# A change to a kernel

A Trainium2 kernel in raw Bass. Each change is traced through the code before it is run; then its result is given, and at the end why.

## The inputs

From the reference program:

~~~python
kernel_name = 'mk_dlrm_tower_d1_rec_r8_0c9b43'
~~~

The reference program's inputs, by name, type and shape:

~~~text
dense_ctx: float32 [512, 16]
ids: int32 [512, 32]
tbl_0: float32 [12500, 64]
tbl_1: float32 [12500, 64]
tbl_2: float32 [1250, 64]
tbl_3: float32 [12500, 64]
tbl_4: float32 [1250, 64]
tbl_5: float32 [1250, 64]
tbl_6: float32 [12500, 64]
tbl_7: float32 [1250, 64]
tbl_8: float32 [125000, 64]
tbl_9: float32 [1250, 64]
tbl_10: float32 [1000, 64]
tbl_11: float32 [1000, 64]
tbl_12: float32 [12500, 64]
tbl_13: float32 [1250, 64]
tbl_14: float32 [125000, 64]
tbl_15: float32 [1250, 64]
tbl_16: float32 [125000, 64]
tbl_17: float32 [1000, 64]
tbl_18: float32 [12500, 64]
tbl_19: float32 [12500, 64]
tbl_20: float32 [1250, 64]
tbl_21: float32 [1250, 64]
tbl_22: float32 [1000, 64]
tbl_23: float32 [1250, 64]
tbl_24: float32 [1000, 64]
tbl_25: float32 [1250, 64]
tbl_26: float32 [1250, 64]
tbl_27: float32 [1250, 64]
tbl_28: float32 [1000, 64]
tbl_29: float32 [1000, 64]
tbl_30: float32 [1250, 64]
tbl_31: float32 [1000, 64]
W_top1: float32 [208, 512]
b_top1: float32 [512]
W_top2: float32 [512, 256]
b_top2: float32 [256]
W_top3: float32 [256, 1]
L0_rec_W0: float32 [128, 1024]
L0_rec_b0: float32 [128]
L0_rec_W1: float32 [128, 2048]
L0_rec_b1: float32 [128]
~~~

## The kernel

This version passes the check below. Lines that stand in the diff are not repeated here, as marked.

~~~python
from contextlib import ExitStack
import numpy as np
import concourse.bass as bass
from concourse import mybir
ALU = mybir.AluOpType
ACT = mybir.ActivationFunctionType
AX_X = mybir.AxisListType.X
F32 = mybir.dt.float32
F32R = mybir.dt.float32r
U32 = mybir.dt.uint32
P = 128
F = 32
D = 64
O = 128
H = O // 2
TB = 8
N = TB * D
Q = 4
FQ = F // Q
# ... lines 20 to 36 stand in the diff
        for part in range(2):
            for m in range(FQ):
                row_f[q * 32 + part * FQ + m] = q * FQ + m
    sel0 = np.zeros((P, C0, P), np.float32)
    for k in range(C0):
        for g in range(4):
            for i in range(F):
                shift = 16 if k == 4 else 4 * k + g
                sel0[row_f == (i + shift) % F, k, g * F + i] = 1.0
    sel1 = np.zeros((P, C1 // Q, P), np.float32)
    for c in range(C1 // Q):
        for j in range(2):
            sel1[(row_f >= 0) & (row_f % FQ == 2 * c + j), c, j * H:(j + 1) * H] = 1.0
    both = np.concatenate([sel0, sel1, np.eye(P, dtype=np.float32)[:, None, :]], axis=1)
    return np.ascontiguousarray(both.reshape(P, -1))
def dlrm_tower(nc, dense, ids, tables, Wt1, bt1, Wt2, bt2, Wt3, W0, b0, W1, b1, consts, out):
    B, ND = dense.shape
    TILES = B // TB
    BG = B // P
# ... lines 56 to 79 stand in the diff
        def pb(name, shape):
            return ctx.enter_context(nc.psum_tensor(name, shape, F32))
# ... lines 82 to 90 stand in the diff
        w0s = sb("w0s", [P, 20, F])
        w_hi = sb("w_hi", [P, C0 + C1, P], F32R)
        w_lo = sb("w_lo", [P, C0 + C1, P], F32R)
        b0_sb = sb("b0_sb", [P, 1])
        b1_sb = sb("b1_sb", [P, 1])
# ... lines 96 to 108 stand in the diff
        zA = sb("zA", [P, B])
        zB = sb("zB", [P, B])
        wtA = sb("wtA", [P, M1])
        wtB = sb("wtB", [P, M1])
        wt2 = sb("wt2", [P, K1, M2])
# ... lines 114 to 137 stand in the diff
        dense_t_done = sem("dense_t_done")
        hid_done = sem("hid_done")
        zeroed = sem("zeroed")
        parts_zeroed = sem("parts_zeroed")
        sel_done = sem("sel_done")
        w0s_done = sem("w0s_done")
        w1s_done = sem("w1s_done")
        transposed = sem("transposed")
        w_hi_done = sem("w_hi_done")
        w_lo_done = sem("w_lo_done")
        rem_w_done = sem("rem_w_done")
        dense_done = sem("dense_done")
        x_in = [sem(f"x_in{k}") for k in range(NBUF)]
        spread_done = sem("spread_done")
        mult_done = sem("mult_done")
        hi_done = sem("hi_done")
        pool_lo_done = sem("pool_lo_done")
        dve_lo_done = sem("dve_lo_done")
        prod_done = sem("prod_done")
        out0_read = sem("out0_read")
        out1_read = sem("out1_read")
        sum0_done = sem("sum0_done")
        sum1_done = sem("sum1_done")
        m1_done = sem("m1_done")
        h1_done = sem("h1_done")
        m2_done = sem("m2_done")
        h2_done = sem("h2_done")
        m3_done = sem("m3_done")
# ... lines 166 to 181 stand in the diff
        block = ctx.enter_context(nc.Block())
        @block.sync
        def _(sp):
            sp.dma_start(idx[:, :, :], ids.rearrange("(g p) f -> p g f", p=P)).then_inc(idx_in, 16)
            sp.dma_start(const[:, :, :], consts.rearrange("p (n m) -> p n m", m=P)).then_inc(c_in, 16)
            sp.dma_start(w0, W0).then_inc(w_in, 16)
            sp.dma_start(w1, W1.rearrange("o (h m) -> o h m", m=F)).then_inc(w_in, 16)
            sp.dma_start(b0_sb[:, :], b0.rearrange("(o a) -> o a", a=1)).then_inc(m_in, 16)
            sp.dma_start(b1_sb[:, :], b1.rearrange("(o a) -> o a", a=1)).then_inc(m_in, 16)
            sp.dma_start(dense_sb[:, :, :], dense.rearrange("(g p) n -> p g n", p=P)).then_inc(m_in, 16)
            sp.wait_ge(zeroed, 2)
            sp.dma_start(wtA[0:ND, :], Wt1[3 * H:3 * H + ND, :]).then_inc(m_in, 16)
            sp.dma_start(wtA[H:P, :], Wt1[0:H, :]).then_inc(m_in, 16)
            sp.dma_start(wtB[:, :], Wt1[H:3 * H, :]).then_inc(m_in, 16)
            sp.dma_start(wt2[:, :, :], Wt2.rearrange("(k p) n -> p k n", p=P)).then_inc(m_in, 16)
# ... lines 197 to 234 stand in the diff
            sp.wait_ge(y_out, 16)
        @block.gpsimd
        def _(pool):
# ... lines 238 to 275 stand in the diff
                if model:
# ... lines 277 to 297 stand in the diff
                act.wait_ge(m1_done, k + 1)
                nc.scalar.activation(h1[:, k, :], mlp1(k), ACT.Relu, bias=bt1_sb[:, k:k + 1]).then_inc(h1_done, 1)
            for k in range(K2):
                act.wait_ge(m2_done, k + 1)
                nc.scalar.activation(h2[:, k, :], mlp2(k), ACT.Relu, bias=bt2_sb[:, k:k + 1]).then_inc(h2_done, 1)
            act.wait_ge(m3_done, 1)
            nc.scalar.activation(y[:, :], mlp3, ACT.Copy).then_inc(y_done, 1)
        @block.vector
        def _(dve):
            nc.vector.memset(parts[:, :, :].bitcast(F32), 0.0).then_inc(parts_zeroed, 1)
            dve.wait_ge(w_in, 32)
            step = F + 1
            def run(at, n):
                return w0[:, at:at + step * (n - 1) + 1:step]
            nc.vector.tensor_copy(w0s[:, 0, :], run(0, F))
            for s in range(1, F // 2):
                nc.vector.tensor_tensor(w0s[:, s, 0:F - s], run(s, F - s), run(F * s, F - s), ALU.add)
                nc.vector.tensor_tensor(w0s[:, s, F - s:F], run(F * (F - s), s), run(F - s, s), ALU.add)
            for r in range(4):
# ... lines 317 to 379 stand in the diff
        def _(pe):
# ... lines 381 to 394 stand in the diff
            last.then_inc(dense_t_done, 1)
            pe.wait_ge(sel_done, 1)
# ... lines 397 to 424 stand in the diff
                    if not (layer == 0 and c == C0 - 1):
# ... lines 426 to 441 stand in the diff
            for k in range(K1):
                nc.tensor.matmul(mlp1(k), wtA[:, k * P:(k + 1) * P], zA[:, :], start=True, stop=False)
                nc.tensor.matmul(mlp1(k), wtB[:, k * P:(k + 1) * P], zB[:, :], start=False, stop=True).then_inc(m1_done, 1)
            for j in range(K2):
                for k in range(K1):
                    pe.wait_ge(h1_done, k + 1)
                    last = nc.tensor.matmul(mlp2(j), wt2[:, k, j * P:(j + 1) * P], h1[:, k, :], start=(k == 0), stop=(k == K1 - 1))
                last.then_inc(m2_done, 1)
            for k in range(K2):
                pe.wait_ge(h2_done, k + 1)
                last = nc.tensor.matmul(mlp3, wt3[:, k:k + 1], h2[:, k, :], start=(k == 0), stop=(k == K2 - 1))
            last.then_inc(m3_done, 1)
_INS = (["dense_ctx", "ids"] + [f"tbl_{f}" for f in range(F)]
        + ["W_top1", "b_top1", "W_top2", "b_top2", "W_top3", "L0_rec_W0", "L0_rec_b0", "L0_rec_W1", "L0_rec_b1"])
def kernel(**inputs):
    import numpy as _np
    import concourse.bacc as _bacc
    from concourse import mybir as _mybir
    from concourse.bass_utils import run_bass_kernel_spmd as _run
    nc = _bacc.Bacc("TRN2", target_bir_lowering=False, num_devices=1)
    arrays, aps = {}, []
    for name in _INS:
        a = _np.ascontiguousarray(inputs[name])
        arrays[f"in_{name}"] = a
        aps.append(nc.dram_tensor(f"in_{name}", a.shape, _mybir.dt.from_np(a.dtype), kind="ExternalInput").ap())
    c = constants()
    arrays["in_constants"] = c
    c_ap = nc.dram_tensor("in_constants", c.shape, _mybir.dt.from_np(c.dtype), kind="ExternalInput").ap()
    out = nc.dram_tensor("out", (inputs["ids"].shape[0], 1), _mybir.dt.float32, kind="ExternalOutput").ap()
    dlrm_tower(nc, aps[0], aps[1], aps[2:2 + F], *aps[2 + F:], c_ap, out)
    r = _run(nc, [arrays], core_ids=[0])
    return r.results[0]["out"]
~~~

## The check

Each version is built for the chip and then run in the instruction-level simulator with its race detector on. The run must end, and the outputs must be finite and agree with the reference within bounds. A version can fail by a data race, a semaphore race, a deadlock, NaN or inf, wrong values, a read of memory that it has not written, or a refusal by the build. The simulator fills memory that was never written with NaN and refuses most reads of bytes that still belong to an earlier tile.

## Change 1, to the kernel above

~~~diff
--- before.py
+++ after.py
@@ -20,17 +20,24 @@
 C0 = 5
 C1 = H * F // P
 NBUF = 4
-ZBUF = 4
-LAG = 3
-GMAX = 3
+PAIR = 2
+RING = 6
+ZRING = 4
+LAG = 4
+AHEAD = 2
 ORDER1 = [(n % Q) * (C1 // Q) + n // Q for n in range(C1)]
-SLOTS = [(0, [0, 1, 2]), (0, [3, 4])]
-for a, b in ((0, 3), (3, 6), (6, 9), (9, 12), (12, 14), (14, 16)):
-    SLOTS.append((1, ORDER1[a:b]))
+PAIRS1 = [ORDER1[a:a + PAIR] for a in range(0, C1, PAIR)]
+SLOTS = [
+    (0, [0, 1], "pool"), (0, [2, 3], "vector"), (1, PAIRS1[0], "pool"), (0, [4], "vector"),
+    (1, PAIRS1[1], "pool"), (1, PAIRS1[2], "pool"), (1, PAIRS1[3], "vector"), (1, PAIRS1[4], "pool"),
+    (1, PAIRS1[5], "pool"), (1, PAIRS1[6], "vector"), (1, PAIRS1[7], "pool"),
+]
 S = len(SLOTS)
-POOL_SHARE = [2, 1, 2, 2, 2, 2, 1, 1]
+FIRST0, LAST0, FIRST1, LAST1 = 0, 3, 2, S - 1
+BANKS = [0, 1, 2, 0, 2, 1, 0, 1, 2, 1, 2]
+POOL_SLOTS = [s for s in range(S) if SLOTS[s][2] == "pool"]
 def slots_of(i, tiles):
-    return [s for s in range(S) if (s >= 2 or i < tiles) and (s < 2 or i > 0)]
+    return [s for s in range(S) if (i > 0 if SLOTS[s][0] else i < tiles)]
 def constants():
     row_f = np.full(P, -1)
     for q in range(Q):
@@ -56,24 +63,32 @@
     M1, M2 = Wt1.shape[1], Wt2.shape[1]
     K1, K2 = M1 // P, M2 // P
     NC = C0 + C1 // Q + 1
+    PIECES = BG * Q
     x_dram = nc.dram_tensor("x_dram", (F, B, D), F32).ap()
     parts_dram = nc.dram_tensor("parts_dram", (Q, 2, FQ, B, D), F32).ap()
-    def group(i, s):
-        if isinstance(i, int) and i == 0:
-            return s
-        if isinstance(i, int) and i == TILES:
-            return S * i - S + s
-        return S * i + (s + 2 - S)
-    def residue(model, s, n):
-        edge = model in (0, TILES)
-        return (s if edge else s + 2) % n
     everything = [(i, s) for i in range(TILES + 1) for s in slots_of(i, TILES)]
+    def number(i, model, s, which=("pool", "vector")):
+        chosen = [g for g in everything if SLOTS[g[1]][2] in which]
+        per = sum(x[2] in which for x in SLOTS)
+        at = chosen.index((model, s))
+        return at if isinstance(i, int) else i * per + (at - model * per)
     def before(i, model, s, lag):
         at = everything.index((model, s)) - lag
-        if at < 0:
-            return None
+        return at_group(i, model, at) if at >= 0 else None
+    def at_group(i, model, at):
         mi, ms = everything[at]
         return i + (mi - model) if mi != model else i, mi, ms
+    def last_user(i, model, s, buffer):
+        for at in range(everything.index((model, s)) - 1, -1, -1):
+            if buffer(everything[at][1]) == buffer(s):
+                return at_group(i, model, at)
+        return None
+    def bank(s):
+        return BANKS[s]
+    def part_buffer(s):
+        return s % RING
+    def z_buffer(s):
+        return POOL_SLOTS.index(s) % ZRING if s in POOL_SLOTS else None
     with ExitStack() as ctx:
         def sb(name, shape, dt=F32):
             return ctx.enter_context(nc.sbuf_tensor(name, shape, dt))
@@ -82,9 +97,11 @@
         def sem(name):
             return ctx.enter_context(nc.semaphore(name))
         idx = sb("idx", [P, BG, F], mybir.dt.int32)
-        emb = sb("emb", [P, BG, F, D])
-        emb_hi = sb("emb_hi", [P, F, D], F32R)
-        emb_lo = sb("emb_lo", [P, F, D], F32R)
+        idx_now = sb("idx_now", [P, FQ], mybir.dt.int32)
+        EMB = Q + AHEAD
+        emb = sb("emb", [P, EMB, FQ, D])
+        emb_hi = sb("emb_hi", [P, EMB, FQ, D], F32R)
+        emb_lo = sb("emb_lo", [P, EMB, FQ, D], F32R)
         const = sb("const", [P, NC, P])
         sel = sb("sel", [P, NC - 1, P], F32R)
         ident = const[:, NC - 1, :]
@@ -96,13 +113,13 @@
         x4 = sb("x4", [P, NBUF, N])
         parts = sb("parts", [P, NBUF, N], F32R)
         hid = sb("hid", [P, NBUF, N])
-        z = sb("z", [P, ZBUF, GMAX, N])
+        z = sb("z", [P, ZRING, PAIR, N])
+        z_hi = sb("z_hi", [P, RING, PAIR, N], F32R)
+        z_lo = sb("z_lo", [P, RING, PAIR, N], F32R)
         z_flat = z[:, :, :, :].rearrange("p b k n -> p (b k n)")
         w0 = z_flat[:, 0:F * F]
         w1 = z_flat[:, F * F:F * F + H * F].rearrange("p (h m) -> p h m", m=F)
-        w1s = z_flat[:, F * F + H * F:F * F + 2 * H * F].rearrange("p (m h) -> p m h", h=H)
-        z_hi = sb("z_hi", [P, ZBUF, GMAX, N], F32R)
-        z_lo = sb("z_lo", [P, ZBUF, GMAX, N], F32R)
+        w1s = hid[:, :, :].rearrange("p b n -> p (b n)").rearrange("p (m h) -> p m h", h=H)
         direct0 = sb("direct0", [P, N])
         direct1 = sb("direct1", [P, N])
         dense_sb = sb("dense_sb", [P, BG, ND])
@@ -114,24 +131,29 @@
         wt3 = sb("wt3", [P, K2])
         bt1_sb = sb("bt1_sb", [P, K1])
         bt2_sb = sb("bt2_sb", [P, K2])
-        h1 = emb[:, 0, :, :].rearrange("p f d -> p (f d)").rearrange("p (k b) -> p k b", k=K1)
-        h2 = emb[:, 1, 0:K2 * B // D, :].rearrange("p f d -> p (f d)").rearrange("p (k b) -> p k b", k=K2)
+        emb_flat = emb[:, :, :, :].rearrange("p e f d -> p (e f d)")
+        h1 = emb_flat[:, 0:K1 * B].rearrange("p (k b) -> p k b", k=K1)
+        h2 = emb_flat[:, K1 * B:(K1 + K2) * B].rearrange("p (k b) -> p k b", k=K2)
         y = sb("y", [1, B])
-        spread = [pb("spread0", [P, GMAX, N]), pb("spread1", [P, GMAX, N])]
+        spread = [pb(f"spread{k}", [P, PAIR, N]) for k in range(3)]
         out0 = pb("out0", [P, N])
         out1 = pb("out1", [P, N])
-        mlp3 = spread[1][0:1, 1, :]
+        mlp3 = spread[2][0:1, 0, :]
+        WGROUP = 3
+        WGROUPS = (C0 + C1) // WGROUP
+        def w_bank(g):
+            return spread[g % 3][:, 0, 0:WGROUP * P].rearrange("p (c n) -> p c n", n=P)
         def mlp1(k):
-            return spread[k // GMAX][:, k % GMAX, :]
+            return spread[k // PAIR][:, k % PAIR, :]
         def mlp2(k):
             return (out0, out1)[k][:, :]
         idx_in = sem("idx_in")
-        gathered = [sem(f"gathered{g}") for g in range(BG)]
+        gathered = [sem(f"gathered{p}") for p in range(EMB)]
         cut_hi = sem("cut_hi")
         cut_lo = sem("cut_lo")
-        stored_x = sem("stored_x")
-        stored_hi = sem("stored_hi")
-        stored_lo = sem("stored_lo")
+        stored = sem("stored")
+        idx_copied = sem("idx_copied")
+        loop_gathered = sem("loop_gathered")
         w_in = sem("w_in")
         c_in = sem("c_in")
         m_in = sem("m_in")
@@ -166,16 +188,22 @@
         y_done = sem("y_done")
         y_out = sem("y_out")
         LOADS = 16 * (Q + Q)
+        STORES = 16 * 3
         FIRST, LAST = 2, TILES - 2
-        assert (LAST - FIRST) % NBUF == 0
+        TURNS = (LAST - FIRST) // NBUF
+        BUSY = PIECES - EMB
+        assert (LAST - FIRST) % NBUF == 0 and BUSY % Q == Q - AHEAD and AHEAD == 2
         def iterations(eng, body):
             for i in range(FIRST):
-                body(i, i)
-            with eng.Fori(0, (LAST - FIRST) // NBUF) as turn:
+                body(i, i, None)
+            with eng.Fori(0, BUSY) as turn:
                 for r in range(NBUF):
-                    body(turn * NBUF + (FIRST + r), FIRST + NBUF + r)
+                    body(turn * NBUF + (FIRST + r), FIRST + NBUF + r, turn if r == NBUF - 1 else None)
+            with eng.Fori(BUSY, TURNS) as turn:
+                for r in range(NBUF):
+                    body(turn * NBUF + (FIRST + r), FIRST + NBUF + r, None)
             for i in range(LAST, TILES + 1):
-                body(i, i)
+                body(i, i, None)
         def landed(i, model):
             first = model % NBUF
             return (i - (first - NBUF)) * (LOADS // NBUF)
@@ -197,38 +225,49 @@
             sp.dma_start(wt3[:, :], Wt3.rearrange("(k p) n -> p (k n)", p=P), allow_slow_non_contiguous=True).then_inc(m_in, 16)
             sp.dma_start(bt1_sb[:, :], bt1.rearrange("(k p) -> p k", p=P), allow_slow_non_contiguous=True).then_inc(m_in, 16)
             sp.dma_start(bt2_sb[:, :], bt2.rearrange("(k p) -> p k", p=P), allow_slow_non_contiguous=True).then_inc(m_in, 16)
-            for g in range(BG):
-                rows = slice(g * P, (g + 1) * P)
-                sp.wait_ge(gathered[g], 16 * F)
-                sp.dma_start(x_dram[:, rows, :].rearrange("f b d -> b f d"), emb[:, g, :, :]).then_inc(stored_x, 16)
-                for part, (src, cut, stored) in enumerate(((emb_hi, cut_hi, stored_hi), (emb_lo, cut_lo, stored_lo))):
-                    sp.wait_ge(cut, g + 1)
-                    for q in range(Q):
-                        sp.dma_start(parts_dram[q, part, :, rows, :].rearrange("m b d -> b m d"),
-                                     src[:, q * FQ:(q + 1) * FQ, :].bitcast(F32)).then_inc(stored, 16)
-            sp.wait_ge(parts_zeroed, 1)
-            sp.wait_ge(stored_x, 16 * BG)
-            sp.wait_ge(stored_hi, 16 * Q * BG)
-            sp.wait_ge(stored_lo, 16 * Q * BG)
+            def store_piece(e, g, q):
+                rows, fields = bass.ds(g * P, P), bass.ds(q * FQ, FQ)
+                sp.dma_start(x_dram[fields, rows, :].rearrange("f b d -> b f d"), emb[:, e, :, :]).then_inc(stored, 16)
+                for part, src in enumerate((emb_hi, emb_lo)):
+                    dst = parts_dram.rearrange("q r m b d -> (q r m) b d")[bass.ds(q * (2 * FQ) + part * FQ, FQ), rows, :]
+                    sp.dma_start(dst.rearrange("m b d -> b m d"), src[:, e, :, :].bitcast(F32)).then_inc(stored, 16)
+            def store_ahead(e):
+                sp.wait_ge(cut_lo, e + 1)
+                store_piece(e, e // Q, e % Q)
             x_cols = x_dram.rearrange("f b d -> f (b d)")
             p_cols = parts_dram.rearrange("q r m b d -> q (r m) (b d)")
             def load(i, model):
                 buf = model % NBUF
                 cols = bass.ds(i * N, N)
                 for q in range(Q):
+                    sp.dma_start(parts[q * 32:q * 32 + 2 * FQ, buf, :].bitcast(F32), p_cols[q, :, cols]).then_inc(x_in[buf], 16)
+                for q in range(Q):
                     sp.dma_start(x4[q * 32:q * 32 + F, buf, :], x_cols[:, cols]).then_inc(x_in[buf], 16)
-                    sp.dma_start(parts[q * 32:q * 32 + 2 * FQ, buf, :].bitcast(F32), p_cols[q, :, cols]).then_inc(x_in[buf], 16)
+            for e in range(Q):
+                store_ahead(e)
+            sp.wait_ge(parts_zeroed, 1)
+            sp.wait_ge(stored, STORES * Q)
             for i in range(NBUF):
                 load(i, i)
+            for e in range(Q, EMB):
+                store_ahead(e)
             def body(i, model):
-                if 0 < model <= TILES - NBUF:
-                    sp.wait_ge(spread_done, group(i, S - 1) + 1)
-                    load(i + (NBUF - 1), model + NBUF - 1)
+                sp.wait_ge(spread_done, number(i, model, LAST1) + 1)
+                load(i + (NBUF - 1), model + NBUF - 1)
             body(1, 1)
-            with sp.Fori(0, (LAST - FIRST) // NBUF - 1) as turn:
+            with sp.Fori(0, BUSY) as turn:
+                piece = turn + EMB
+                g, q = sp.snap(piece // Q), sp.snap(piece % Q)
+                sp.wait_ge(stored, STORES * piece)
                 for r in range(NBUF):
                     body(turn * NBUF + (FIRST + r), FIRST + NBUF + r)
-            for i in range(LAST - NBUF, TILES):
+                sp.wait_ge(cut_lo, piece + 1)
+                store_piece(0, g, q)
+            sp.wait_ge(stored, STORES * PIECES)
+            with sp.Fori(BUSY, TURNS - 1) as turn:
+                for r in range(NBUF):
+                    body(turn * NBUF + (FIRST + r), FIRST + NBUF + r)
+            for i in range(LAST - NBUF, TILES - NBUF + 1):
                 body(i, i)
             sp.wait_ge(y_done, 1)
             sp.dma_start(out.rearrange("(a b) n -> a (b n)", a=1), y[:, :]).then_inc(y_out, 16)
@@ -238,38 +277,66 @@
             nc.gpsimd.memset(wtA[:, :], 0.0).then_inc(zeroed, 1)
             nc.gpsimd.memset(zA[:, :], 0.0).then_inc(zeroed, 1)
             pool.wait_ge(idx_in, 16)
-            for g in range(BG):
-                for f in range(F):
+            for e in range(EMB):
+                for f in range(FQ):
+                    field = e % Q * FQ + f
                     pool.indirect_dma_start(
-                        emb[:, g, f, :], None, tables[f],
-                        bass.IndirectOffsetOnAxis(ap=idx[:, g, f:f + 1].bitcast(U32), axis=0),
-                    ).then_inc(gathered[g], 16)
-            def body(i, model):
+                        emb[:, e, f, :], None, tables[field],
+                        bass.IndirectOffsetOnAxis(ap=idx[:, e // Q, field:field + 1].bitcast(U32), axis=0),
+                    ).then_inc(gathered[e], 16)
+            def body(i, model, between=()):
+                between = list(between)
                 for s in slots_of(model, TILES):
-                    n, buf = group(i, s), residue(model, s, ZBUF)
-                    k = POOL_SHARE[s]
-                    pool.wait_ge(hi_done, n + 1)
-                    nc.gpsimd.tensor_tensor(z_lo[:, buf, 0:k, :], z[:, buf, 0:k, :],
-                                            z_hi[:, buf, 0:k, :].bitcast(F32), ALU.subtract).then_inc(pool_lo_done, 1)
-            iterations(pool, body)
+                    if s in POOL_SLOTS:
+                        pool.wait_ge(hi_done, number(i, model, s) + 1)
+                        buf = part_buffer(s)
+                        nc.gpsimd.tensor_tensor(z_lo[:, buf, :, :], z[:, z_buffer(s), :, :],
+                                                z_hi[:, buf, :, :].bitcast(F32), ALU.subtract).then_inc(pool_lo_done, 1)
+                        if between:
+                            between.pop(0)()
+            def busy_turn(turn, k, g):
+                q = (k + AHEAD) % Q
+                def fetch_indices():
+                    pool.wait_ge(stored, STORES * (turn + EMB))
+                    nc.gpsimd.tensor_copy(idx_now[:, :], idx[:, g, q * FQ:(q + 1) * FQ]).then_inc(idx_copied, 1)
+                    pool.wait_ge(idx_copied, turn + 1)
+                def gather(f):
+                    pool.indirect_dma_start(
+                        emb[:, 0, f, :], None, tables[q * FQ + f],
+                        bass.IndirectOffsetOnAxis(ap=idx_now[:, f:f + 1].bitcast(U32), axis=0),
+                    ).then_inc(loop_gathered, 16)
+                steps = [fetch_indices] + [lambda f=f: gather(f) for f in range(FQ)]
+                for r in range(NBUF):
+                    body(turn * NBUF + (FIRST + r), FIRST + NBUF + r, steps[3 * r:3 * r + 3])
+            for i in range(FIRST):
+                body(i, i)
+            with pool.Fori(0, BUSY // Q) as v:
+                for k in range(Q):
+                    busy_turn(v * Q + k, k, bass.ds(v + (1 + (k >= Q - AHEAD)), 1))
+            for k in range(BUSY % Q):
+                busy_turn(BUSY // Q * Q + k, k, BG - 1)
+            with pool.Fori(BUSY, TURNS) as turn:
+                for r in range(NBUF):
+                    body(turn * NBUF + (FIRST + r), FIRST + NBUF + r)
+            for i in range(LAST, TILES + 1):
+                body(i, i)
         @block.scalar
         def _(act):
             act.wait_ge(w_in, 32)
             nc.scalar.activation(w1s.rearrange("p m h -> p h m"), w1, ACT.Copy).then_inc(w1s_done, 1)
             act.wait_ge(c_in, 16)
             nc.scalar.activation(sel[:, :, :], const[:, 0:NC - 1, :], ACT.Copy).then_inc(sel_done, 1)
-            for c in range(0, C0 + C1, GMAX):
-                act.wait_ge(transposed, c // GMAX + 1)
-                nc.scalar.activation(w_hi[:, c:c + GMAX, :], spread[c // GMAX % 2][:, :, 0:P], ACT.Copy).then_inc(w_hi_done, 1)
-            for g in range(BG):
-                act.wait_ge(gathered[g], 16 * F)
-                if g:
-                    act.wait_ge(stored_hi, 16 * Q * g)
-                    act.wait_ge(cut_lo, g)
-                nc.scalar.activation(emb_hi[:, :, :], emb[:, g, :, :], ACT.Copy).then_inc(cut_hi, 1)
+            for g in range(WGROUPS):
+                act.wait_ge(transposed, g + 1)
+                nc.scalar.activation(w_hi[:, g * WGROUP:(g + 1) * WGROUP, :], w_bank(g), ACT.Copy).then_inc(w_hi_done, 1)
+            def cut(e):
+                nc.scalar.activation(emb_hi[:, e, :, :], emb[:, e, :, :], ACT.Copy).then_inc(cut_hi, 1)
+            for e in range(Q):
+                act.wait_ge(gathered[e], 16 * FQ)
+                cut(e)
             act.wait_ge(m_in, 16 * 10)
             def evacuate0(i, model):
-                act.wait_ge(prod_done, group(i, 1) + 1)
+                act.wait_ge(prod_done, number(i, model, LAST0) + 1)
                 buf = model % NBUF
                 nc.scalar.activation(hid[0:H, buf, :], out0[0:H, :], ACT.Relu, bias=b0_sb[0:H, :])
                 nc.scalar.activation(hid[H:P, buf, :], out0[0:H, :], ACT.Relu, bias=b0_sb[0:H, :]).then_inc(hid_done, 1)
@@ -277,21 +344,32 @@
                     act.wait_ge(sum0_done, i)
                 nc.scalar.activation(direct0[H:P, :], out0[H:P, :], ACT.Relu, bias=b0_sb[H:P, :]).then_inc(out0_read, 1)
             def evacuate1(t, model):
-                act.wait_ge(prod_done, group(t + 1, S - 1) + 1)
+                act.wait_ge(prod_done, number(t + 1, model + 1, LAST1) + 1)
                 if model:
                     act.wait_ge(sum1_done, t)
                 nc.scalar.activation(direct1[:, :], out1[:, :], ACT.Relu, bias=b1_sb[:, :]).then_inc(out1_read, 1)
-            def body(i, model):
+            def body(i, model, turn):
                 for s in slots_of(model, TILES):
-                    n, buf, k = group(i, s), residue(model, s, ZBUF), len(SLOTS[s][1])
-                    act.wait_ge(mult_done, n + 1)
-                    if before(i, model, s, ZBUF):
-                        act.wait_ge(prod_done, n + (1 - ZBUF))
-                    nc.scalar.activation(z_hi[:, buf, 0:k, :], z[:, buf, 0:k, :], ACT.Copy).then_inc(hi_done, 1)
-                    if s == (1 if model == 0 else 5) and model < TILES:
+                    k, on_pool = len(SLOTS[s][1]), s in POOL_SLOTS
+                    act.wait_ge(mult_done, number(i, model, s) + 1)
+                    if (old := last_user(i, model, s, part_buffer)):
+                        act.wait_ge(prod_done, number(*old) + 1)
+                    src = z[:, z_buffer(s), 0:k, :] if on_pool else spread[bank(s)][:, 0:k, :]
+                    nc.scalar.activation(z_hi[:, part_buffer(s), 0:k, :], src, ACT.Copy).then_inc(hi_done, 1)
+                    if (model, s) == (1, 1):
+                        evacuate0(0, 0)
+                    if s == 8 and 0 < model < TILES:
                         evacuate0(i, model)
-                    if s == (5 if model == TILES else 3) and model >= 2:
+                    if s == (7 if model == TILES else 4) and model >= 2:
                         evacuate1(i - 2, model - 2)
+                    if (model, s) == (1, 6):
+                        for e in range(Q, EMB):
+                            act.wait_ge(gathered[e], 16 * FQ)
+                            cut(e)
+                    if s == 6 and turn is not None:
+                        act.wait_ge(loop_gathered, 16 * FQ * (turn + 1))
+                        act.wait_ge(stored, STORES * (turn + EMB))
+                        cut(0)
             iterations(act, body)
             evacuate1(TILES - 1, TILES - 1)
             for k in range(K1):
@@ -317,63 +395,71 @@
                 nc.vector.tensor_copy(w0s[:, 16 + r, 0:F // 2], run(F // 2, F // 2))
                 last = nc.vector.tensor_copy(w0s[:, 16 + r, F // 2:F], run(F * (F // 2), F // 2))
             last.then_inc(w0s_done, 1)
-            for c in range(0, C0 + C1, GMAX):
-                dve.wait_ge(w_hi_done, c // GMAX + 1)
-                nc.vector.tensor_tensor(w_lo[:, c:c + GMAX, :], spread[c // GMAX % 2][:, :, 0:P],
-                                        w_hi[:, c:c + GMAX, :].bitcast(F32), ALU.subtract).then_inc(w_lo_done, 1)
-            dve.wait_ge(w_lo_done, (C0 + C1) // GMAX)
+            for g in range(WGROUPS):
+                dve.wait_ge(w_hi_done, g + 1)
+                part = slice(g * WGROUP, (g + 1) * WGROUP)
+                nc.vector.tensor_tensor(w_lo[:, part, :], w_bank(g), w_hi[:, part, :].bitcast(F32), ALU.subtract).then_inc(w_lo_done, 1)
+            dve.wait_ge(w_lo_done, WGROUPS)
             for a in (F, 3 * F):
                 last = nc.vector.tensor_copy(w_hi[a:a + F, C0 - 1, :], w_lo[a:a + F, C0 - 1, :])
             last.then_inc(rem_w_done, 1)
             dve.wait_ge(zeroed, 2)
             dve.wait_ge(dense_t_done, 1)
             nc.vector.tensor_copy(zA[0:ND, :], out0[0:ND, :]).then_inc(dense_done, 1)
-            for g in range(BG):
-                dve.wait_ge(cut_hi, g + 1)
-                if g:
-                    dve.wait_ge(stored_lo, 16 * Q * g)
-                nc.vector.tensor_tensor(emb_lo[:, :, :], emb[:, g, :, :], emb_hi[:, :, :].bitcast(F32),
+            def cut(e, number):
+                dve.wait_ge(cut_hi, number + 1)
+                nc.vector.tensor_tensor(emb_lo[:, e, :, :], emb[:, e, :, :], emb_hi[:, e, :, :].bitcast(F32),
                                         ALU.subtract).then_inc(cut_lo, 1)
+            for e in range(Q):
+                cut(e, e)
             def low_parts(i, model, s):
-                n, buf, k = group(i, s), residue(model, s, ZBUF), len(SLOTS[s][1])
-                a = POOL_SHARE[s]
-                dve.wait_ge(hi_done, n + 1)
-                if s == 1:
-                    nc.vector.tensor_tensor(z_hi[H:P, buf, 1, :], z[H:P, buf, 1, :], z_hi[H:P, buf, 1, :].bitcast(F32),
+                buf, src = part_buffer(s), spread[bank(s)]
+                dve.wait_ge(hi_done, number(i, model, s) + 1)
+                if SLOTS[s][1] == [C0 - 1]:
+                    nc.vector.tensor_tensor(z_hi[H:P, buf, 0, :], src[H:P, 0, :], z_hi[H:P, buf, 0, :].bitcast(F32),
                                             ALU.subtract).then_inc(dve_lo_done, 1)
                 else:
-                    nc.vector.tensor_tensor(z_lo[:, buf, a:k, :], z[:, buf, a:k, :], z_hi[:, buf, a:k, :].bitcast(F32),
+                    nc.vector.tensor_tensor(z_lo[:, buf, :, :], src[:, :, :], z_hi[:, buf, :, :].bitcast(F32),
                                             ALU.subtract).then_inc(dve_lo_done, 1)
             def sum_over_d(dst, src, i, done):
                 nc.vector.tensor_reduce(dst[:, bass.ds(i * TB, TB)], src.rearrange("p (b d) -> p b d", d=D),
                                         AX_X, ALU.add).then_inc(done, 1)
-            def body(i, model):
+            def body(i, model, turn):
                 for s in slots_of(model, TILES):
-                    n, buf, k = group(i, s), residue(model, s, ZBUF), len(SLOTS[s][1])
-                    layer = SLOTS[s][0]
-                    dve.wait_ge(spread_done, n + 1)
-                    if layer == 0 and s == 0:
+                    layer, k = SLOTS[s][0], len(SLOTS[s][1])
+                    dve.wait_ge(spread_done, number(i, model, s) + 1)
+                    if s == FIRST0:
                         dve.wait_ge(x_in[model % NBUF], landed(i, model))
-                    if s == 2:
+                    if s == FIRST1:
                         dve.wait_ge(hid_done, i)
-                    if before(i, model, s, ZBUF):
-                        dve.wait_ge(pool_lo_done, n + (1 - ZBUF))
+                    dst = spread[bank(s)][:, 0:k, :]
+                    if s in POOL_SLOTS:
+                        dst = z[:, z_buffer(s), 0:k, :]
+                        if (old := last_user(i, model, s, z_buffer)):
+                            dve.wait_ge(pool_lo_done, number(*old, ("pool",)) + 1)
                     factor = x4[:, model % NBUF, :] if layer == 0 else hid[:, (model - 1) % NBUF, :]
-                    nc.vector.tensor_tensor(z[:, buf, 0:k, :], spread[s % 2][:, 0:k, :],
+                    nc.vector.tensor_tensor(dst, spread[bank(s)][:, 0:k, :],
                                             factor.unsqueeze(1).broadcast_to([P, k, N]), ALU.mult).then_inc(mult_done, 1)
-                    if (one := before(i, model, s, 1)):
-                        low_parts(*one)
-                    if s == 7 and 0 < model < TILES:
+                    old = before(i, model, s, 1)
+                    if old and old[2] not in POOL_SLOTS and (model, s) != (1, 0):
+                        low_parts(*old)
+                    if (model, s) == (0, LAST0):
+                        low_parts(i, model, s)
+                    if s == LAST1 and 0 < model < TILES:
                         dve.wait_ge(out0_read, i + 1)
                         sum_over_d(zA[H:P, :], direct0[H:P, :], i, sum0_done)
-                    if s == 3 and model == 1:
+                    if (model, s) == (1, 5):
                         dve.wait_ge(out0_read, 1)
                         sum_over_d(zA[H:P, :], direct0[H:P, :], 0, sum0_done)
-                    if s == (7 if model == TILES else 5) and model >= 2:
+                    if s == (9 if model == TILES else 7) and model >= 2:
                         dve.wait_ge(out1_read, i - 1)
                         sum_over_d(zB, direct1[:, :], i - 2, sum1_done)
+                    if (model, s) == (1, 8):
+                        for e in range(Q, EMB):
+                            cut(e, e)
+                    if s == 8 and turn is not None:
+                        cut(0, turn + EMB)
             iterations(dve, body)
-            low_parts(TILES, TILES, S - 1)
             dve.wait_ge(out1_read, TILES)
             sum_over_d(zB, direct1[:, :], TILES - 1, sum1_done)
         @block.tensor
@@ -381,14 +467,14 @@
             pe.wait_ge(c_in, 16)
             pe.wait_ge(w0s_done, 1)
             pe.wait_ge(w1s_done, 1)
-            for c in range(C0 + C1):
-                at = c // GMAX
-                if c % GMAX == 0 and at >= 2:
-                    pe.wait_ge(w_lo_done, at - 1)
-                src = w0s[:, 4 * c:4 * c + 4, :] if c < C0 else w1s[:, 2 * (c - C0):2 * (c - C0) + 2, :]
-                last = nc.tensor.transpose(spread[at % 2][:, c % GMAX, 0:P], src, ident)
-                if c % GMAX == GMAX - 1:
-                    last.then_inc(transposed, 1)
+            for g in range(WGROUPS):
+                if g >= 3:
+                    pe.wait_ge(w_lo_done, g - 2)
+                for k in range(WGROUP):
+                    c = g * WGROUP + k
+                    src = w0s[:, 4 * c:4 * c + 4, :] if c < C0 else w1s[:, 2 * (c - C0):2 * (c - C0) + 2, :]
+                    last = nc.tensor.transpose(w_bank(g)[:, k, :], src, ident)
+                last.then_inc(transposed, 1)
             pe.wait_ge(m_in, 16 * 10)
             for g in range(BG):
                 last = nc.tensor.transpose(out0[0:ND, g * P:(g + 1) * P], dense_sb[:, g, :], ident)
@@ -397,28 +483,30 @@
             pe.wait_ge(rem_w_done, 1)
             pe.wait_ge(dense_done, 1)
             def spread_group(i, model, s):
-                layer, chunks = SLOTS[s]
-                if s == 0:
+                layer, chunks, _ = SLOTS[s]
+                if s == FIRST0:
                     pe.wait_ge(x_in[model % NBUF], landed(i, model))
-                if before(i, model, s, 2):
-                    pe.wait_ge(mult_done, group(i, s) - 1)
+                if (old := last_user(i, model, s, bank)):
+                    if old[2] in POOL_SLOTS:
+                        pe.wait_ge(mult_done, number(*old) + 1)
+                    else:
+                        pe.wait_ge(dve_lo_done, number(*old, ("vector",)) + 1)
                 for at, c in enumerate(chunks):
                     if layer == 0:
                         w, x = sel[:, c, :], parts[:, model % NBUF, :]
                     else:
                         q, buf = c // (C1 // Q), (model - 1) % NBUF
                         w, x = sel[32 * q:32 * q + 32, C0 + c % (C1 // Q), :], parts[32 * q:32 * q + 32, buf, :]
-                    last = nc.tensor.matmul(spread[s % 2][:, at, :], w, x, start=True, stop=True)
+                    last = nc.tensor.matmul(spread[bank(s)][:, at, :], w, x, start=True, stop=True)
                 last.then_inc(spread_done, 1)
             def products(i, model, s):
-                layer, chunks = SLOTS[s]
-                buf, base, out_bank = residue(model, s, ZBUF), (0, C0)[layer], (out0, out1)[layer]
-                if s == 0 and model > 0:
+                layer, chunks, kind = SLOTS[s]
+                buf, base, out_bank = part_buffer(s), (0, C0)[layer], (out0, out1)[layer]
+                if s == FIRST0 and model > 0:
                     pe.wait_ge(out0_read, i)
-                if s == 2 and model > 1:
+                if s == FIRST1 and model > 1:
                     pe.wait_ge(out1_read, i - 1)
-                pe.wait_ge(pool_lo_done, group(i, s) + 1)
-                pe.wait_ge(dve_lo_done, group(i, s) + 1)
+                pe.wait_ge(pool_lo_done if kind == "pool" else dve_lo_done, number(i, model, s, (kind,)) + 1)
                 passes = []
                 for at, c in enumerate(chunks):
                     passes.append((w_hi[:, base + c, :], z_hi[:, buf, at, :]))
@@ -426,16 +514,16 @@
                         passes.append((w_lo[:, base + c, :], z_hi[:, buf, at, :]))
                         passes.append((w_hi[:, base + c, :], z_lo[:, buf, at, :]))
                 for m, (w, x) in enumerate(passes):
-                    last = nc.tensor.matmul(out_bank[:, :], w, x, start=(s in (0, 2) and m == 0),
-                                            stop=(s in (1, 7) and m == len(passes) - 1))
+                    last = nc.tensor.matmul(out_bank[:, :], w, x, start=(s in (FIRST0, FIRST1) and m == 0),
+                                            stop=(s in (LAST0, LAST1) and m == len(passes) - 1))
                 last.then_inc(prod_done, 1)
-            def body(i, model):
+            def body(i, model, turn):
                 for s in slots_of(model, TILES):
                     spread_group(i, model, s)
                     if (old := before(i, model, s, LAG)):
                         products(*old)
             iterations(pe, body)
-            for s in range(S - LAG, S):
+            for _, s in everything[-LAG:]:
                 products(TILES, TILES, s)
             pe.wait_ge(sum0_done, TILES)
             pe.wait_ge(sum1_done, TILES)
~~~

### Trace

1. The diff in order, without judgement.
- Constants: `PAIR=2`, `RING=6`, `ZRING=4`, `LAG=4`, `AHEAD=2`, eleven slots tagged pool or vector, `BANKS`, a new `slots_of`.
- Helpers: `number`, `at_group`, `last_user`, `bank`, `part_buffer`, `z_buffer` replace `group` and `residue`.
- SBUF: `idx_now`; `emb`, `emb_hi`, `emb_lo` become six-piece buffers; `z` is [P,4,2,512], `z_hi` and `z_lo` [P,6,2,512]; `w1s` moves into `hid`; `h1`, `h2` into `emb_flat`.
- PSUM: three `spread` tiles of two banks, `w_bank`, new `mlp1`, `mlp3`.
- Semaphores: `gathered` per piece, one `stored`, `idx_copied`, `loop_gathered`.
- `iterations` gets two loops and a `turn`.
- SP: piece stores mixed with loads. Pool: gathers inside the loop. ACT, DVE, PE: vector slots work in PSUM.

2. Sizes. The old `h1` view fills `emb[:, 0]`, 32*64 = 2048 = K1*B; the 512-wide `mlp1` is read into a B-wide row, so B = 512, K1 = 4, and two `mlp2` banks give K2 at most 2. Then BG = 4, TILES = 64, PIECES = 16, EMB = 6, BUSY = 10, TURNS = 15. The assert holds: 60 % 4 = 0, 10 % 4 = 2. `emb_flat` has 6*8*64 = 3072 elements, exactly (4+2)*512. PSUM is 3*2+1+1 = 8 banks. The resized buffers shrink from 120 KiB to 100 KiB per partition. `w0` and `w1` end at 3072 of `z`'s 4096; `w1s` needs 2048, and `hid` has 2048.

3. Does `w1s` in `hid` get overwritten early? PE transposes read it; the first `hid` write is `evacuate0(0, 0)`, behind `prod_done`, which PE raises after those transposes. The first `z` write, over `w0` and `w1`, is behind `spread_done`, and PE waited `w0s_done` and `w1s_done` first. Both are ordered.

4. Weight groups: 21/3 = 7. Group 3 reuses `spread[0]` after `w_lo_done` 1, group 6 after 4. The first spreads have no `last_user`; `pe.wait_ge(rem_w_done, 1)` comes after DVE's `dve.wait_ge(w_lo_done, WGROUPS)`, so all three tiles are free.

5. Numbering. Iteration 0 has slots 0, 1, 3; iterations 1 to 63 all eleven; 64 has eight. For a loop value, `i * per + (at - model * per)` is linear from iteration 1 on. Models 6 to 9 look back at most to 5, matching i = 2 looking back to 1, which is full. Counts agree per kind: seven pool, four vector.

6. PSUM reuse. Previous users of a bank: 0 after 6, 1 after 9, 2 after 10, 3 after 0, 4 after 2, 5 after 1, 6 after 3, 7 after 5, 8 after 4, 9 after 7, 10 after 8. For pool slots the sole reader is the DVE multiply, so `mult_done` suffices. For vector slots DVE multiplies in place, ACT reads after `mult_done`, DVE subtracts after `hi_done`, and PE waits `dve_lo_done`. The Trainium skill's PSUM page says any two engines meeting in one bank and quadrant collide; this chain serialises all three. Each DVE op has one PSUM input, as that page demands.

7. Can the in-place slots deadlock? `low_parts(s)` runs after the multiply of s+1, and no s+1 needs the bank of a vector s, except (1,0), which needs bank 0 from (0,3). That one is handled: `if (model, s) == (0, LAST0)` runs it at once, and (1,0) skips it. At (1,1) ACT waits for the product of (0,3), issued after spread (1,3); that spread needs only the multiply of (1,0). DVE at (1,2) waits for `hid_done` 1, which follows. The cycle does not form.

8. Rings. `z_hi` buffers: 6 after 0, 0 after the previous 6, 4 after the previous 10; the nearest distance is 5, also for (64,8) after (64,2), above LAG = 4. ACT waits `prod_done` of that user, and `z_lo` follows `hi_done`. `z` buffers for 0,2,4,5,7,8,10 are 0,1,2,3,0,1,2; DVE waits `pool_lo_done`, which also covers ACT's read. Slot 3's lone chunk uses index 0 throughout.

9. Evacuation. Product 3 is issued after spread 7, and `evacuate0` stands at slot 8. Product 10 of the prior iteration is issued after spread 3, and `evacuate1` stands at slot 4; in iteration 64 after spread 6, at slot 7. PE's product (64,2) follows spread 7 and needs 63 reads, which ACT gives after slot 7. `out1_read` reaches 64 with the last call.

10. Loads against stores in DRAM. Turn t loads tiles 4t+5 to 4t+8 after `stored` >= 48*(t+6), pieces 0 to t+5. At t = 2 tile 16 needs pieces up to 7, present; at t = 6 tile 32 needs 11, present; at t = 10 tile 48 needs 15, after `STORES * PIECES`. Tail bodies 58 to 60 load 61 to 63. Overlapping stores and loads touch different rows, g versus an earlier group.

11. Can `stored` be met by a later piece, as the skill's DMA page warns for shared semaphores? At each waited value 48*n exactly n pieces have been issued: piece t+6 is stored only after its cut, which needs the gather behind Pool's own wait. It cannot be met early. `loop_gathered` is likewise waited only at its full total.

12. Slot 0 of `emb`. Pool's gather for piece t+6 follows `stored` for t+6 pieces, so the older reads are done. `idx_now` is rewritten after the former gathers ended, and `pool.wait_ge(idx_copied, turn + 1)` covers the cross-core hazard. Field index (k+2)%4 and g = v+1 or v+2 match (t+6)%4 and //4; turns 8 and 9 give g = 3. Nine steps fit in r = 0 to 2; ACT cuts at r = 3, slot 6, DVE at slot 8, SP stores after. No wait points back.

13. Build questions. `nc.gpsimd.tensor_copy(idx_now[:, :], idx[:, g, ...])` with `bass.ds(..., 1)` may give [P,1,8] against [P,8]; element counts agree, and the Trainium skill does not say whether the builder minds. `piece // Q` on a loop value is also unseen. Neither is a shown fault.

14. Tail. `h1` and `h2` overwrite `emb` long after the last store, ordered through SP's wait, loads, PE. `mlp1` uses spreads 0 and 1, whose last DVE reads precede the final products.

15. Weighing: no ordering or count fails. The riskiest new access is the regather into `emb[:, 0]` beside the stores, closed by `pool.wait_ge(stored, STORES * (turn + EMB))`. The remaining doubt is a builder refusal of the one-wide index slice. The forecast is a pass.

Verdict before the run: it passes the check (chance of passing: 80 in 100).

### Result

The version failed with a data race.

~~~text
RaceCondition: Single-core race (core 0)
WRITE(z_lo) without proper synchronization with prior op READ(z_lo) which is PE instruction #2722, but this WRITE is only synchronized with PE instructions through #2719.
Prior Instruction I-4204 :  PE Matmult out=[dt.float32@out1_set:[[512, 128], [1, 512]]] in=[dt.float32r@z_lo_set:[[6144, 128], [1, 512]], dt.float32r@w_hi_set+1792:[[2688, 128], [1, 128]]] start_tensor_calc=False stop_tensor_calc=False tile_size=(128, 128) tile_position=(0, 0) 
Current Instruction I-1311 :  PL TensorTensor wait:S[hi_done]>=59 out=[dt.float32r@z_lo_set:[[6144, 128], [1, 1024]]] in=[dt.float32@z_set:[[4096, 128], [1, 1024]], dt.float32@z_hi_set:[[6144, 128], [1, 1024]]] op=AluOpType.subtract  update:S[pool_lo_done]++1
~~~

## Trying a fix

The Pool write waits for `hi_done` 59 and fills z_lo buffer 0, so it uses model 6, slot 0: its index is 3 + 5*11 = 58. The prior PE read is slot 6 (`w_hi` chunk 14). Counting transposes and matmuls, its third pass in iteration n is number 82*n + 16, so #2722 is iteration 33; #2719 ends spread (33,10). The writer is therefore iteration 34. Pool's peeled `busy_turn(BUSY // Q * Q + k, k, BG - 1)` passes turn 8 as an int, so i = 34 with model 6, and the added `return at if isinstance(i, int)` drops the offset: 59 instead of 367. Iterations 34 to 41 all wait too low. The repair must count from i always; doing it in `number` covers every caller, since i == model still gives `at`.

~~~diff
--- before.py
+++ after.py
@@ -72,5 +72,5 @@
         per = sum(x[2] in which for x in SLOTS)
         at = chosen.index((model, s))
-        return at if isinstance(i, int) else i * per + (at - model * per)
+        return i * per + (at - model * per)
     def before(i, model, s, lag):
         at = everything.index((model, s)) - lag
~~~

Slot 0 of iteration 34 now waits for 34*11 + 58 - 66 + 1 = 367, behind ACT's `prod_done` wait for product (33,6). Calls with i equal to model and loop values keep their counts, so no other engine changes. Turns 8 and 9 use pieces 14 and 15, whose indices and `stored` counts fit. The new risk is only a later fault that the early stop hid, in the last gathers, the third loop or the tail; a pass is likely. Chance of passing: 89 in 100.

The patched version passed the check.

The pass confirms the count as the fault and shows that no second one was hidden from this check; the patched version was not run on a chip. The patch cures the fault: it puts back the intended waits and adds none beyond them. The mixed loads and stores, the in-loop gathers and the in-place vector slots all stay. Every caller goes through `number`, so no other place needs mending.

## Why change 1 failed

The short form `return at` is right only if `i == model`. Before the change, `group` read only ints 0 and `TILES` specially and counted every other tile from `i`, and Pool ran through `iterations`, whose ints equal their models. A chip would be harmed: by the code, in iterations 34 to 41 Pool no longer waits for ACT's `z_hi` or for PE's read, and the Trainium skill's overview says engines synchronise only through semaphores.

The trace in hindsight. Step 5 fell short. It checked `i * per + (at - model * per)` "for a loop value" and did not test `return at if isinstance(i, int)` against all callers. Step 12 stood on the place: "turns 8 and 9 give g = 3" checks the gather's group and field, but not the `body(turn * NBUF + (FIRST + r), FIRST + NBUF + r, ...)` inside that call, which with `turn` = 8 is `body(34, 6, ...)`.

Step 8's reuse argument for `z_lo`, "`z_lo` follows `hi_done`", holds only when the wait carries the right count, so it fails in those eight tiles. Its "which also covers ACT's read" leans on the same wait: there Pool raises `pool_lo_done` without waiting for ACT's copy of the same slot, so that count by itself does not cover ACT's read of that slot's `z`. Step 15's "no ordering or count fails" falls with it. The builder doubt of step 13 is answered by the patched version, which keeps those expressions and builds.

The sizes in step 2 and the DRAM tiles in step 10 recount correctly. Step 8's "the nearest distance is 5" does not: (1, 0) reuses buffer 0 three groups after (0, 0), and (1, 1) reuses buffer 1 three groups after (0, 1), below `LAG`. That does no harm, since products (0, 0) and (0, 1) follow spreads (1, 1) and (1, 2), and neither spread waits for those later copies. Iteration 64 lacks slots 0, 1 and 3, so its first reuses are as near or nearer: (64, 2) reuses buffer 2 three groups after (63, 8), and (64, 4) reuses buffer 4 two groups after (63, 10). Products (63, 8) and (63, 10) follow spreads (64, 4) and (64, 6), and neither of these waits for the copy that needs its product, so no deadlock forms there either.

To carry over. When a helper chooses its formula by `isinstance(i, int)`, list every caller, above all the leftover turns of a partly unrolled loop, and check that each int satisfies what that branch assumes, here `i == model`.
